# A change to a kernel

A Trainium2 kernel in Tile for eight cores. Each change is traced through the code before it is run; then its result is given, and at the end why.

## The inputs

The reference program's inputs, by name, type and shape, before any split over the cores:

~~~text
x: bfloat16 [128, 64, 128]
ctx_1024: bfloat16 [128, 64, 128]
L0_attn_Wq: bfloat16 [128, 1024]
L0_attn_bq: bfloat16 [1024]
L0_attn_Wk: bfloat16 [128, 1024]
L0_attn_bk: bfloat16 [1024]
L0_attn_Wv: bfloat16 [128, 1024]
L0_attn_bv: bfloat16 [1024]
L0_attn_Wproj: bfloat16 [1024, 128]
L0_attn_bproj: bfloat16 [128]
L0_attn_wq_feat: bfloat16 [64, 32]
L0_attn_wk_feat: bfloat16 [64, 32]
L0_xattn_Wq: bfloat16 [128, 128]
L0_xattn_bq: bfloat16 [128]
L0_xattn_Wk: bfloat16 [128, 128]
L0_xattn_bk: bfloat16 [128]
L0_xattn_Wv: bfloat16 [128, 128]
L0_xattn_bv: bfloat16 [128]
L0_xattn_Wo: bfloat16 [128, 128]
L0_xattn_bo: bfloat16 [128]
L0_ffn_W_fc: bfloat16 [512, 128]
L0_ffn_ln_w: bfloat16 [512]
L0_ffn_ln_b: bfloat16 [512]
L0_ffn_W_proj: bfloat16 [128, 512]
~~~

## The kernel

This version passes the check below.

~~~python
from functools import cache
import ml_dtypes
import numpy as np
from concourse import mybir
from concourse.libnrt import (PhysicalAddress, get_dma_mask_from_physical, logical_to_physical_core_id)
F32 = mybir.dt.float32
BF = mybir.dt.bfloat16
ACT = mybir.ActivationFunctionType
ALU = mybir.AluOpType
AX = mybir.AxisListType
_C = ("core_a", "core_b", "hbm")
def input_shard_spec():
    return {"x": (_C, None, None), "ctx_1024": (_C, None, None)}
@cache
def _routes():
    res = []
    for par in (0, 1):
        phys = [logical_to_physical_core_id(lg, par, trn_type="TRN2") for lg in range(128)]
        m = {}
        for lg, ph in enumerate(phys):
            c = lg - lg % 8
            tot = sum(bin(get_dma_mask_from_physical(phys[c + r], phys[c])).count("1") for r in range(1, 8))
            m[ph] = (lg % 8, PhysicalAddress.from_phys(phys[c]), get_dma_mask_from_physical(ph, phys[c]), tot)
        res.append(m)
    return res
def _tables():
    p = np.arange(128)
    cols = {}
    cols["idn"] = np.eye(128)
    cols["cen"] = np.eye(128) - 1.0 / 128
    cols["par2"] = (p[:, None] // 64 == np.arange(2)[None])
    cols["jh"] = (p[:, None] // 8 % 4 == np.arange(4)[None])
    cols["jm"] = -1.0 * (p[:, None] % 4 == np.arange(4)[None])
    cols["tm"] = -1e-6 * (p[:, None] // 16 == np.arange(4)[None])
    cols["mh"] = -0.5 * np.ones((128, 4))
    g = np.arange(16)
    cols["hm"] = ((np.arange(4)[:, None] == g[None] // 4)[None] & (p[:, None, None] // 32 == g[None, None] % 4)).reshape(128, 64)
    c = np.arange(8)
    cols["vm"] = (g[None, None] == (2 * c[None, :] + p[:, None] // 64)[:, :, None]).reshape(128, 128)
    cols["hb"] = (p[:, None] // 8 == g[None])
    cols["hh"] = (p[:, None] // 8 == p[None] // 8)
    cols["sel"] = (p[:, None, None] % 32 == (2 * np.arange(2)[:, None] + np.arange(128)[None] // 64)[None]).reshape(128, 256)
    off, o = {}, 0
    for k, v in cols.items():
        off[k] = (o, o + v.shape[1])
        o += v.shape[1]
    tab = np.concatenate([v.astype(np.float32) for v in cols.values()], axis=1).astype(ml_dtypes.bfloat16)
    return tab, off
def kernel(tc, ins, outs):
    nc = tc.nc
    out = outs[0]
    NOSYNC = mybir.DependencyInfo(mybir.DependencyClass.NoSync, mybir.DependencyReason.DATA)
    V, S, P, T = nc.vector, nc.scalar, nc.gpsimd, nc.tensor
    from contextlib import ExitStack
    with ExitStack() as st:
        cst = st.enter_context(tc.sbuf_pool(name="cst", bufs=1))
        big = st.enter_context(tc.sbuf_pool(name="big", bufs=1))
        hp = st.enter_context(tc.sbuf_pool(name="hp", bufs=2))
        up = st.enter_context(tc.sbuf_pool(name="up", bufs=4))
        psp = [st.enter_context(tc.psum_pool(name=f"psp{i}", bufs=n)) for i, n in enumerate((3, 3, 2))]
        cur = [0]
        chain = {}
        def ps(shape=(128, 512), dt=F32, pool=None):
            return psp[cur[0] if pool is None else pool].tile(list(shape), dt, tag="ps", name="ps")
        def dep(a, b):
            tc.add_manual_dep(a, b.name, NOSYNC, reason="order")
        def mm(key, o, l, r, start=True, stop=True, chk=False):
            i = T.matmul(o, lhsT=l, rhs=r, start=start, stop=stop, skip_group_check=chk)
            i = i.ins
            if key is not None:
                k = id(key)
                if k in chain:
                    dep(i, chain[k][1])
                chain[k] = (key, i)
            return i
        def tr(o, i, idn):
            return T.transpose(o, i, idn)
        blk = tc.block(name="main", schedule_with_timeline_sim=True)
        blk.__enter__()
        S.preload_act_table_set("natural_log_exp_and_others")
        xin = ins["x"][:, :, :].rearrange("b s d -> (b s) d")
        cin = ins["ctx_1024"][:, :, :].rearrange("b s d -> (b s) d")
        x_nat = big.tile([128, 8, 128], BF, name="x_nat")
        c_nat = big.tile([128, 8, 128], BF, name="c_nat")
        wk_n = big.tile([128, 1024], BF, name="wk_n")
        wq_n = big.tile([128, 1024], BF, name="wq_n")
        wv_n = big.tile([128, 1024], BF, name="wv_n")
        wp_n = big.tile([128, 8, 128], BF, name="wp_n")
        rows = cst.tile([64, 128], BF, name="rows")
        rows2 = cst.tile([64, 128], BF, name="rows2")
        wf = cst.tile([128, 2, 32], BF, name="wf")
        xw = big.tile([128, 4, 128], BF, name="xw")
        wfc = big.tile([128, 4, 128], BF, name="wfc")
        wpr = big.tile([128, 512], BF, name="wpr")
        tab_np, off = _tables()
        NT = tab_np.shape[1]
        tab_d = nc.inline_tensor(tab_np, name="tab_d")
        tab = cst.tile([128, NT], BF, name="tab")
        cut = off["hh"][0]
        xv = xin.rearrange("(t p) d -> p t d", p=128)
        R_BQ, R_BK, R_XQ, R_XK, R_BV, R_BP, R_XV, R_XO, R_LW, R_LB, NR = 0, 8, 16, 17, 18, 26, 27, 28, 29, 33, 37
        P.memset(rows[:], 0.0)
        P.memset(rows2[:], 0.0)
        def rowload(eng, nm, r0, n):
            eng.dma_start(out=(rows if r0 < R_BV else rows2)[r0:r0 + n, :], in_=ins[nm][:].rearrange("(r f) -> r f", r=n))
        nc.sync.dma_start(out=wk_n[:], in_=ins["L0_attn_Wk"][:, :])
        nc.scalar.dma_start(out=tab[:, 0:cut], in_=tab_d[:, 0:cut])
        for qi, nm in ((1, "L0_attn_wk_feat"), (0, "L0_attn_wq_feat")):
            for j in range(2):
                P.dma_start(out=wf[64 * j:64 * j + 64, qi, :], in_=ins[nm][:, :])
        nc.sync.dma_start(out=x_nat[:], in_=xv)
        nc.scalar.dma_start(out=wq_n[:], in_=ins["L0_attn_Wq"][:, :])
        nc.sync.dma_start(out=c_nat[:], in_=cin.rearrange("(t p) d -> p t d", p=128))
        rowload(nc.scalar, "L0_attn_bq", R_BQ, 8)
        rowload(nc.scalar, "L0_attn_bk", R_BK, 8)
        for i, nm in enumerate(("L0_xattn_Wq", "L0_xattn_Wk", "L0_xattn_Wv", "L0_xattn_Wo")):
            nc.sync.dma_start(out=xw[:, i, :], in_=ins[nm][:, :])
        rowload(nc.scalar, "L0_xattn_bq", R_XQ, 1)
        rowload(nc.scalar, "L0_xattn_bk", R_XK, 1)
        nc.sync.dma_start(out=tab[:, cut:NT], in_=tab_d[:, cut:NT])
        nc.sync.dma_start(out=wp_n[:], in_=ins["L0_attn_Wproj"][:, :].rearrange("(c p) d -> p c d", p=128))
        nc.sync.dma_start(out=wv_n[:], in_=ins["L0_attn_Wv"][:, :])
        rowload(nc.sync, "L0_attn_bv", R_BV, 8)
        rowload(nc.sync, "L0_attn_bproj", R_BP, 1)
        rowload(nc.sync, "L0_xattn_bv", R_XV, 1)
        rowload(nc.sync, "L0_xattn_bo", R_XO, 1)
        nc.sync.dma_start(out=wfc[:], in_=ins["L0_ffn_W_fc"][:, :].rearrange("(c p) d -> p c d", p=128))
        nc.sync.dma_start(out=wpr[:], in_=ins["L0_ffn_W_proj"][:, :])
        rowload(nc.sync, "L0_ffn_ln_w", R_LW, 4)
        rowload(nc.sync, "L0_ffn_ln_b", R_LB, 4)
        def tb(nm):
            return tab[:, off[nm][0]:off[nm][1]]
        E = cst.tile([64, 4, 4, 128], BF, name="E")
        P.tensor_copy(out=E[:].rearrange("k t g (j f) -> k (t g j) f", f=32),
                      in_=tab[0:64, 0:64].unsqueeze(2).to_broadcast([64, 64, 32]))
        idn, cen, par2 = tb("idn"), tb("cen"), tb("par2")
        hm = tb("hm").rearrange("p (g h) -> p g h", g=4)
        vm, hb, hh = tb("vm").rearrange("p (c h) -> p c h", c=8), tb("hb"), tb("hh")
        sel = tb("sel").rearrange("p (a m) -> p a m", a=2)
        f0, f1 = off["jh"][0], off["mh"][1]
        tabf = cst.tile([128, f1 - f0], F32, name="tabf")
        V.tensor_copy(out=tabf[:], in_=tab[:, f0:f1])
        jh, jm, tm, mhalf = (tabf[:, off[k][0] - f0:off[k][1] - f0] for k in ("jh", "jm", "tm", "mh"))
        EB = cst.tile([128, 4, 128], BF, name="EB")
        P.memset(EB[:], 0.0)
        BO = cst.tile([128, 128], BF, name="BO")
        P.memset(BO[:], 0.0)
        L0 = cst.tile([128, 128], BF, name="L0")
        P.memset(L0[:], 0.0)
        P.memset(L0[0:1, :], 1.0)
        bvbd = big.tile([128, 8, 65], BF, name="bvbd")
        onesc = cst.tile([128, 128], BF, name="onesc")
        P.memset(onesc[:], -1.0)
        ones32 = cst.tile([128, 128], F32, name="ones32")
        P.memset(ones32[:], 1.0)
        RT, mx = [], []
        for H in range(2):
            r_ = cst.tile([128, 128], BF, name=f"RT{H}")
            P.memset(r_[64:128, :], 1.0)
            RT.append(r_)
            m_ = cst.tile([128, 4, 4, 32], BF, name=f"mx{H}")
            P.memset(m_[:], 0.0)
            mx.append(m_)
        vaug = big.tile([128, 16, 8, 9], BF, name="vaug")
        P.memset(vaug[:], 1.0)
        wc = big.tile([128, 4, 130], BF, name="wc")
        P.memset(wc[:], 1.0)
        PARTS = [(0, 0, 4), (1, 0, 2), (1, 2, 2)]
        z3s = {}
        for k, n in (((0, 0), 4), ((1, 0), 2), ((1, 2), 2)):
            z3s[k] = big.tile([128, n, 129], F32, name=f"z3_{k[0]}{k[1]}")
            P.memset(z3s[k][:, :, 128:129], 128e-5 ** 0.5)
        epsc = cst.tile([128, 1], F32, name="epsc")
        P.memset(epsc[:], 1e-5)
        every = [big.tile([128, 7, 128 * n], BF, name=f"every{i}") for i, (_, _, n) in enumerate(PARTS)]
        dni, ksi, rti, lnx, xwi = [], [], [], [], []
        late, lastpow = [None], [None]
        def evac(o, i, on):
            i = (S.copy if on == "S" else V.tensor_copy)(out=o, in_=i)
            if on == "V":
                late[0] = i.ins
        def trans8(src_of, n=8):
            p = ps((128, n, 128), BF)
            for i in range(n):
                tr(p[:, i, :], src_of(i), idn)
            return p
        xT = big.tile([128, 1024], BF, name="xT")
        wT = {}
        def wtrans(nm, wn):
            p = trans8(lambda i: wn[:, 128 * i:128 * i + 128])
            w = big.tile([128, 8, 128], BF, name="wT" + nm)
            (S.copy if nm == "v" else V.tensor_copy)(out=w[:], in_=p[:])
            wT[nm] = w
        def xtrans(H):
            p = trans8(lambda i: x_nat[:, 4 * H + i, :], 4)
            (V.tensor_copy if H else S.copy)(out=xT[:].rearrange("d (t p) -> d t p", t=8)[:, 4 * H:4 * H + 4], in_=p[:])
        wkf = big.tile([128, 512], BF, name="wkf")
        wqf = big.tile([128, 512], BF, name="wqf")
        def fold(nm, qi, dst):
            for j in range(2):
                p = ps((128, 8, 32))
                sl = slice(64 * j, 64 * j + 64)
                for c in range(8):
                    mm(None, p[:, c, :], wT[nm][sl, c, :], wf[sl, qi, :])
                (V.tensor_copy if j else S.copy)(out=dst[:].rearrange("d (c j f) -> d j c f", c=8, j=2)[:, j], in_=p[:])
        cols = cst.tile([128, 64], F32, name="cols")
        colb = cst.tile([128, 64], BF, name="colb")
        bqk = cst.tile([128, 4], F32, name="bqk")
        bqi = []
        cq = cst.tile([128, 64], BF, name="cq")
        xqk = cst.tile([128, 2], F32, name="xqk")
        def rowcols():
            p = ps((128, 64), BF)
            tr(p[:], rows[:], idn[0:64, 0:64])
            V.tensor_copy(out=xqk[:], in_=p[:, R_XQ:R_XK + 1])
            V.tensor_copy(out=cq[:], in_=p[:])
        def qkbias():
            p = ps()
            for c in range(8):
                for j in range(2):
                    i = 2 * (c % 2) + j
                    sl = slice(64 * j, 64 * j + 64)
                    o = p[32 * i:32 * i + 32, c // 2:c // 2 + 1]
                    mm(p, o, wf[sl, 0, :], cq[sl, R_BQ + c:R_BQ + c + 1], True, False)
                    mm(p, o, wf[sl, 1, :], cq[sl, R_BK + c:R_BK + c + 1], False, True)
            bqi.append(V.tensor_copy(out=bqk[:], in_=p[:, 0:4]).ins)
        def smallcols():
            p = ps((128, 64), BF)
            tr(p[:], rows2[:], idn[0:64, 0:64])
            V.tensor_copy(out=cols[:], in_=p[:])
            V.tensor_copy(out=colb[:], in_=p[:])
        Mh = big.tile([128, 16, 128], BF, name="Mh")
        bvi = []
        def mprep():
            wpm = cst.tile([128, 8], F32, name="wpm")
            dep(V.tensor_reduce(out=wpm[:], in_=wp_n[:], axis=AX.X, op=ALU.add).ins, xwi[0])
            P.tensor_scalar(out=wpm[:], in0=wpm[:], scalar1=1.0 / 128, scalar2=None, op0=ALU.mult)
            wp_c = big.tile([128, 8, 128], BF, name="wp_c")
            bvi.append(P.tensor_tensor(out=wp_c[:], in0=wp_n[:], in1=wpm[:].unsqueeze(2).to_broadcast([128, 8, 128]),
                                          op=ALU.subtract).ins)
            return wp_c
        def mprep2(wp_c):
            for j in range(2):
                for hf in range(2):
                    p = ps((128, 4, 128))
                    for i in range(4):
                        c = 4 * hf + i
                        mm(None, p[:, i, :], wT["v"][64 * j:64 * j + 64, c, :], wp_c[64 * j:64 * j + 64, c, :])
                    dst = Mh[:].rearrange("d (c j) o -> d j c o", j=2)[:, j, 4 * hf:4 * hf + 4, :]
                    (V.tensor_copy if hf else S.copy)(out=dst, in_=p[:])
        def bprep(wp_c):
            P.tensor_tensor(out=bvbd[:, :, 0:64].rearrange("p c (t h) -> p c t h", t=4),
                            in0=colb[:, R_BV:R_BV + 8].unsqueeze(2).unsqueeze(3).to_broadcast([128, 8, 4, 16]),
                            in1=vm.unsqueeze(2).to_broadcast([128, 8, 4, 16]), op=ALU.mult)
            P.tensor_copy(out=bvbd[:, :, 64], in_=colb[:, R_BV:R_BV + 8])
            p = ps()
            for c in range(8):
                mm(p, p[0:65, 0:128], bvbd[:, c, :], wp_c[:, c, :], c == 0, c == 7, True)
            mm(p, p[64:65, 0:128], colb[:, R_BP:R_BP + 1], cen, False, True, True)
            V.tensor_tensor(out=EB[0:64], in0=p[0:64, 0:128].unsqueeze(1).to_broadcast([64, 4, 128]),
                            in1=tm[0:64].unsqueeze(2).to_broadcast([64, 4, 128]), op=ALU.mult)
            S.copy(out=EB[64:65], in_=p[64:65, 0:128].unsqueeze(1).to_broadcast([1, 4, 128]))
        xwT = big.tile([128, 4, 128], BF, name="xwT")
        cT = big.tile([128, 1024], BF, name="cT")
        KT = big.tile([128, 16, 64], BF, name="KT")
        Kbd = big.tile([128, 16, 4, 64], BF, name="Kbd")
        WQ, WK, WV, WO = range(4)
        bq_s = cst.tile([128, 1], F32, name="bq_s")
        sm = 8.0 ** -0.5
        def xprep():
            p = trans8(lambda i: xw[:, i, :], 3)
            xwi.append(V.tensor_copy(out=xwT[:, 0:3, :], in_=p[:]).ins)
        def xprep_o():
            p = ps()
            mm(None, p[:, 0:128], xw[:, WO, :], cen)
            V.tensor_copy(out=xwT[:, WO, :], in_=p[:, 0:128])
        def cprep():
            p = trans8(lambda i: c_nat[:, i, :])
            V.tensor_copy(out=cT[:].rearrange("d (t p) -> d t p", t=8), in_=p[:])
        def kproj():
            for hf in range(2):
                p = ps()
                mm(None, p[:], xwT[:, WK, :], cT[:, 512 * hf:512 * hf + 512])
                S.activation(out=KT[:, 8 * hf:8 * hf + 8, :].rearrange("p b k -> p (b k)"), in_=p[:], func=ACT.Identity,
                             bias=xqk[:, 1:2], scale=1.0)
        flag = cst.tile([1, 1], mybir.dt.int32, name="flag")
        qb = cst.tile([1, 1], F32, name="qb")
        def gram():
            p = ps()
            mm(None, p[:, 0:128], xwT[:, WQ, :], xwT[:, WQ, :])
            gm = cst.tile([128, 128], F32, name="gm")
            st2 = cst.tile([128, 2], F32, name="st2")
            V.tensor_tensor(out=gm[:], in0=p[:, 0:128], in1=hh, op=ALU.mult)
            V.tensor_reduce(out=st2[:, 0:1], in_=gm[:], axis=AX.X, op=ALU.add, apply_absolute_value=True)
            V.tensor_tensor(out=st2[:, 1:2], in0=xqk[:, 0:1], in1=xqk[:, 0:1], op=ALU.mult)
            st2b = cst.tile([128, 2], BF, name="st2b")
            V.tensor_scalar(out=st2b[:], in0=st2[:], scalar1=1.01, scalar2=None, op0=ALU.mult)
            return st2b
        def gram2(st2b):
            p = ps((128, 2, 128))
            for i in range(2):
                mm(None, p[0:1, i, :], st2b[:, i:i + 1], idn)
            m2 = cst.tile([1, 2], F32, name="mq2")
            V.tensor_reduce(out=m2[:], in_=p[0:1], axis=AX.X, op=ALU.max)
            V.tensor_scalar(out=qb[:], in0=m2[:, 0:1], scalar1=143.0 / 88.0, scalar2=m2[:, 1:2], op0=ALU.mult, op1=ALU.add)
        def scorebound():
            ksq = cst.tile([128, 1024], BF, name="ksq")
            kt = KT[:].rearrange("p b k -> p (b k)")
            for hf in range(2):
                sl = slice(512 * hf, 512 * hf + 512)
                ki = V.tensor_tensor(out=ksq[:, sl], in0=kt[:, sl], in1=kt[:, sl], op=ALU.mult)
            dep(ksi[0], ki.ins)
            p = ps((128, 8, 16))
            for t in range(8):
                mm(None, p[:, t, :], ksq[:, 128 * t:128 * t + 128], hb)
            st1 = cst.tile([128, 1], F32, name="st1")
            st1b = cst.tile([128, 1], BF, name="st1b")
            V.tensor_reduce(out=st1[:], in_=p[:].rearrange("p t h -> p (t h)"), axis=AX.X, op=ALU.max)
            V.tensor_scalar(out=st1b[:], in0=st1[:], scalar1=1.01, scalar2=None, op0=ALU.mult)
            return st1b
        def scorebound2(st1b):
            p = ps()
            mm(None, p[0:1, 0:128], st1b[:], idn)
            m1 = cst.tile([1, 1], F32, name="mk1")
            V.tensor_reduce(out=m1[:], in_=p[0:1, 0:128], axis=AX.X, op=ALU.max)
            (V.tensor_scalar(out=flag[:], in0=m1[:], scalar1=qb[:], scalar2=4900.0 / 11.0, op0=ALU.mult,
                                       op1=ALU.is_le).ins)
        def kbd():
            P.tensor_scalar(out=bq_s[:], in0=xqk[:, 0:1], scalar1=sm, scalar2=None, op0=ALU.mult)
            for hf in range(2):
                for j in range(4):
                    dep(V.tensor_scalar(out=Kbd[:, 8 * hf:8 * hf + 8, j, :], in0=KT[:, 8 * hf:8 * hf + 8, :],
                                        scalar1=jh[:, j:j + 1], scalar2=None, op0=ALU.mult).ins, late[0])
        def xprep2():
            for hf in range(2):
                p = ps((128, 8, 8, 8))
                for i in range(8):
                    b = 8 * hf + i
                    for jj in range(2):
                        mm(None, p[64 * jj:64 * jj + 64, i], cT[:, 64 * b:64 * b + 64],
                           xwT[:, WV, :].rearrange("c (g j d) -> c j g d", g=8, j=2)[:, jj])
                evac(vaug[:, 8 * hf:8 * hf + 8, :, 0:8], p[:], "VS"[hf])
            p = ps()
            mm(p, p[0:1, 0:128], colb[:, R_XO:R_XO + 1], cen, True, False)
            mm(p, p[0:1, 0:128], colb[:, R_XV:R_XV + 1], xwT[:, WO, :], False, True)
            V.tensor_copy(out=BO[0:1, :], in_=p[0:1, 0:128])
        cb = cst.tile([128, 128], F32, name="cb")
        hmn = cst.tile([128, 128], F32, name="hmn")
        def fprep():
            asum = cst.tile([128, 2], F32, name="asum")
            for i, w in ((0, wfc[:].rearrange("p c d -> p (c d)")), (1, wpr[:])):
                ja = up.tile([128, 512], BF, name="ja")
                S.activation(out=ja[:], in_=w, func=ACT.Abs, accum_out=asum[:, i:i + 1])
            return asum
        def fprep1(asum):
            p = ps()
            mm(None, p[:, 0:2], ones32[:], asum[:])
            thr = cst.tile([128, 2], F32, name="thr")
            nth = cst.tile([128, 2], F32, name="nth")
            V.tensor_scalar(out=thr[:], in0=p[:, 0:2], scalar1=0.5 / 65536, scalar2=0.5e-6, op0=ALU.mult, op1=ALU.add)
            V.tensor_scalar(out=nth[:], in0=thr[:], scalar1=-1.0, scalar2=None, op0=ALU.mult)
            return thr, nth
        def fprep1b(tn):
            thr, nth = tn
            tern = []
            for i, w in ((0, wfc[:].rearrange("p c d -> p (c d)")), (1, wpr[:])):
                a = cst.tile([128, 512], BF, name=f"ta{i}")
                b = cst.tile([128, 512], BF, name=f"tb{i}")
                q = cst.tile([128, 512], BF, name=f"tq{i}")
                dep(V.tensor_scalar(out=a[:], in0=w, scalar1=thr[:, i:i + 1], scalar2=None, op0=ALU.is_gt).ins, late[0])
                dep(V.tensor_scalar(out=b[:], in0=w, scalar1=nth[:, i:i + 1], scalar2=None, op0=ALU.is_lt).ins, late[0])
                P.tensor_tensor(out=q[:], in0=a[:], in1=b[:], op=ALU.subtract)
                tern.append(q)
            return tern
        wfpT = big.tile([128, 8, 128], BF, name="wfpT")
        wfT, wpT = wfpT[:, 0:4, :].rearrange("d c h -> d (c h)"), wfpT[:, 4:8, :]
        wpc = big.tile([128, 4, 128], BF, name="wpc")
        lnbb = cst.tile([128, 4, 128], BF, name="lnbb")
        def fprep2(tern):
            p = trans8(lambda i: tern[i // 4][:, 128 * (i % 4):128 * (i % 4) + 128])
            p2 = ps()
            for c in range(4):
                mm(None, p2[:, c:c + 1], tern[1][:, 128 * c:128 * c + 128], onesc[:, 0:1])
            return p, p2
        def fprep2b(pp):
            p, p2 = pp
            V.tensor_copy(out=wfpT[:], in_=p[:])
            wbar = cst.tile([128, 4], F32, name="wbar")
            V.tensor_scalar(out=wbar[:], in0=p2[:, 0:4], scalar1=1.0 / 128, scalar2=None, op0=ALU.mult)
            bc = [128, 4, 128]
            P.tensor_tensor(out=wpc[:], in0=wpT, in1=wbar[:].unsqueeze(2).to_broadcast(bc), op=ALU.add)
            P.tensor_tensor(out=wc[:, :, 0:128], in0=wpc[:], in1=cols[:, R_LW:R_LW + 4].unsqueeze(2).to_broadcast(bc), op=ALU.mult)
            P.tensor_copy(out=lnbb[:], in_=colb[:, R_LB:R_LB + 4].unsqueeze(2).to_broadcast(bc))
        def fprep3():
            p = ps()
            for c in range(4):
                mm(p, p[:, 0:128], onesc[:], wc[:, c, 0:128], c == 0, c == 3)
            V.tensor_copy(out=hmn[:], in_=p[:, 0:128])
            p = ps()
            for c in range(4):
                mm(p, p[:, 0:128], lnbb[:, c, :], wpc[:, c, :], c == 0, c == 3)
            V.tensor_copy(out=cb[:], in_=p[:, 0:128])
        def rsqrt(v, nm, n=4, eps=None):
            y = hp.tile([128, n], F32, name=f"rs_y{nm}{n}")
            if eps is not None:
                P.tensor_scalar(out=v[:], in0=v[:], scalar1=eps, scalar2=None, op0=ALU.add)
            lastpow[0] = P.tensor_tensor(out=y[:], in0=v[:], in1=mhalf[:, 0:n], op=ALU.pow).ins
            return y
        def lnstat(zs, n):
            ss = hp.tile([128, n], F32, name=f"lss{n}")
            for u in range(n):
                junk = up.tile([128, 129], BF, name="lj3")
                if n == 4:
                    V.scalar_tensor_tensor(out=junk[:], in0=zs[:, u, :], scalar=1.0 / 128, in1=zs[:, u, :], op0=ALU.mult,
                                           op1=ALU.mult, accum_out=ss[:, u:u + 1])
                    continue
                S.activation(out=junk[:], in_=zs[:, u, :], func=ACT.Square, scale=128.0 ** -0.5,
                             accum_out=ss[:, u:u + 1])
            return rsqrt(ss, "l", n)
        def lnmul(zs, rs, dst, n=4):
            n = dst.shape[1]
            V.tensor_tensor(out=dst, in0=zs, in1=rs[:].unsqueeze(2).to_broadcast([128, n, 128]), op=ALU.mult)
        def lnorm(zs, dst, act):
            ss = hp.tile([128, 4], F32, name="lsn")
            for u in range(4):
                junk = up.tile([128, 128], BF, name="lj")
                S.activation(out=junk[:], in_=zs[:, u, :], func=ACT.Square, scale=128.0 ** -0.5, accum_out=ss[:, u:u + 1])
            if act:
                rs = hp.tile([128, 4], F32, name="lrs")
                S.activation(out=rs[:], in_=ss[:], func=ACT.Ln, bias=epsc[:], scale=1.0)
                lnx.append(S.activation(out=rs[:], in_=rs[:], func=ACT.Exp, scale=-0.5).ins)
            else:
                rs = rsqrt(ss, "l", 4, 1e-5)
            lnmul(zs[:], rs, dst)
        kp = big.tile([128, 8, 512], BF, name="kp")
        qp = big.tile([128, 4, 1024], BF, name="qp")
        GT = big.tile([128, 16, 16, 32], BF, name="GT")
        CP = big.tile([128, 16, 4, 128], BF, name="CP")
        x1T, x1s, x2s, qns, QTs, KSs, Rs, xcs, x2Ts, x2cs, gTs, FY, Oss = ([None] * 2 for _ in range(13))
        Sps, zos, sqs, ycs = {}, {}, {}, []
        last_exp = [None]
        def attn_k(H, ts=range(4)):
            for tH in ts:
                t = 4 * H + tH
                p = ps()
                mm(None, p[:], xT[:, 128 * t:128 * t + 128], wkf[:])
                ki = S.activation(out=kp[:, t, :], in_=p[:], func=ACT.Exp)
                if H and tH:
                    dep(ki.ins, lnx[-1])
        def attn_q(H, gs=range(4)):
            T0 = 512 * H
            for g in gs:
                p = ps()
                mm(None, p[:], wqf[:, 128 * g:128 * g + 128], xT[:, T0:T0 + 512])
                S.activation(out=qp[:, g, T0:T0 + 512], in_=p[:], func=ACT.Exp, bias=bqk[:, g:g + 1], scale=1.0)
        def attn_g(H, on, tHs=range(4)):
            for tH in tHs:
                t = 4 * H + tH
                for par in range(2):
                    p = ps()
                    sl = slice(64 * par, 64 * par + 64)
                    mm(None, p[:], x_nat[sl, t, :], kp[sl, t, :])
                    evac(GT[:, 2 * t + par].rearrange("d h f -> d (h f)"), p[:], on[2 * tH + par])
        def attn_ks(H):
            p = ps((128, 8, 4))
            for tH in range(4):
                for g in range(4):
                    mm(None, p[:, 2 * tH:2 * tH + 2, g], kp[:, 4 * H + tH, 128 * g:128 * g + 128], par2)
            KS = hp.tile([128, 8, 4, 16], BF, name="KS")
            ksi.append(V.tensor_tensor(out=KS[:], in0=p[:].unsqueeze(3).to_broadcast([128, 8, 4, 16]),
                                       in1=hm.unsqueeze(1).to_broadcast([128, 8, 4, 16]), op=ALU.mult).ins)
            KSs[H] = KS
        def attn_d(H):
            T0, KS = 512 * H, KSs[H]
            p = ps((128, 4, 16))
            for b in range(8):
                par = b % 2
                for g in range(4):
                    mm(p, p[64 * par:64 * par + 64, b // 2, :], qp[:, g, T0 + 64 * b:T0 + 64 * b + 64], KS[:, b, g, :],
                       g == 0, g == 3)
            dn = hp.tile([128, 64], F32, name="dn")
            (V.tensor_scalar(out=dn[:], in0=p[:].rearrange("p t h -> p (t h)"), scalar1=1e-6, scalar2=None,
                                       op0=ALU.add).ins)
            R = hp.tile([128, 64], BF, name="R")
            with nc.allow_low_precision(reason="bf16 operand"):
                dni.append(V.reciprocal(out=R[:], in_=dn[:]).ins)
            Rs[H] = R
        def attn_rt(H):
            R = Rs[H]
            p = ps((64, 128), BF)
            tr(p[:], R[:], idn)
            rti.append(V.tensor_copy(out=RT[H][0:64, :], in_=p[:]).ins)
        def attn_e(H):
            T0 = 512 * H
            qn = hp.tile([128, 4, 512], BF, name="qn")
            for g in range(4):
                p = ps((128, 4, 128))
                for tH in range(4):
                    mm(None, p[:, tH, :], E[:, tH, g, :], RT[H][0:64, :])
                V.tensor_tensor(out=qn[:, g, :], in0=qp[:, g, T0:T0 + 512], in1=p[:].rearrange("p t k -> p (t k)"),
                                op=ALU.mult)
            qns[H] = qn
        def attn_c(H, on, bs=range(8)):
            for b in bs:
                bb = 8 * H + b
                p = ps((128, 4, 128))
                for g in range(4):
                    for i in range(4):
                        mm(None, p[32 * i:32 * i + 32, g, :], GT[:, bb, 4 * g + i, :], Mh[:, 4 * g + i, :])
                evac(CP[:, bb], p[:], on[b])
        def attn_z1(H):
            zos[H] = z = ps((128, 4, 128))
            for tH in range(4):
                t = 4 * H + tH
                mm(z, z[:, tH, :], xT[:, 128 * t:128 * t + 128], cen, tH == 0, False, True)
                mm(z, z[:, tH, :], RT[H][:], EB[:, tH, :], False, False, True)
        def attn_z(H):
            qn, z = qns[H], zos[H]
            for tH in range(4):
                for g in range(4):
                    for par in range(2):
                        b = 2 * tH + par
                        mm(z, z[64 * par:64 * par + 64, tH, :], qn[:, g, 64 * b:64 * b + 64], CP[:, 8 * H + b, g, :],
                           False, g == 3, True)
            x1 = hp.tile([128, 4, 128], BF, name="x1")
            lnorm(z, x1[:], True)
            x1s[H] = x1
        def attn_t(H):
            x1 = x1s[H]
            p = trans8(lambda i: x1[:, i, :], 4)
            xt = hp.tile([128, 4, 128], BF, name="x1T")
            V.tensor_copy(out=xt[:].rearrange("d u p -> d p u"), in_=p[:].rearrange("d t k -> d (t k)").rearrange("d (p u) -> d p u", u=4))
            x1T[H] = xt
        def xattn_q(H):
            p = ps()
            mm(None, p[:].rearrange("d (p u) -> d p u", u=4), xwT[:, WQ, :], x1T[H][:].rearrange("d u p -> d p u"))
            QT = hp.tile([128, 8, 64], BF, name="QT")
            S.activation(out=QT[:].rearrange("p b q -> p (b q)"), in_=p[:], func=ACT.Identity, bias=bq_s[:], scale=sm)
            QTs[H] = QT
        nmxs = [None, None]
        def xattn_m(H, safe):
            QT = QTs[H]
            if not safe:
                for dp in range(2):
                    for r in range(4):
                        A = ps((128, 2, 4, 64))
                        rs = slice(32 * r, 32 * r + 32)
                        for i in range(2):
                            for par in range(2):
                                b = 4 * dp + 2 * i + par
                                mm(None, A[64 * par:64 * par + 64, i].rearrange("p j k -> p (j k)"), QT[rs, b, :],
                                   Kbd[rs, 8 * H + b].rearrange("p j k -> p (j k)"))
                        V.tensor_reduce(out=mx[H][:, 2 * dp:2 * dp + 2, r, 0:4], in_=A[:], axis=AX.X, op=ALU.max)
                p = trans8(lambda i: mx[H][:, i].rearrange("p r j -> p (r j)"), 4)
                nmx = hp.tile([128, 512], BF, name="nmx")
                V.tensor_scalar(out=nmx[:], in0=p[:].rearrange("m t q -> m (t q)"), scalar1=-1.0, scalar2=None, op0=ALU.mult)
                nmxs[H] = nmx
        def xattn_s(H, rp, safe):
                QT, nmx = QTs[H], nmxs[H]
                Sp = [ps((128, 8, 64)), ps((128, 8, 64))]
                prs = [(r, rp % 2) for r in (2 * (rp // 2), 2 * (rp // 2) + 1)]
                if not safe:
                    for Si, (r, jp) in zip(Sp, prs):
                        rs = slice(32 * r, 32 * r + 32)
                        mm(Si, Si[:].rearrange("p b q -> p (b q)"), sel[rs, jp, :], nmx[rs, :], True, False, True)
                for b in range(8):
                    for Si, (r, jp) in zip(Sp, prs):
                        rs = slice(32 * r, 32 * r + 32)
                        mm(Si, Si[:, b, :], Kbd[rs, 8 * H + b, 2 * jp:2 * jp + 2, :].rearrange("p j k -> p (j k)"),
                           QT[rs, b, :], safe, True, not safe)
                Sps[H, rp] = []
                for Si, (r, jp) in zip(Sp, prs):
                    Pt = up.tile([128, 8, 64], BF, name="Pt")
                    ei = S.activation(out=Pt[:].rearrange("p b q -> p (b q)"), in_=Si[:].rearrange("p b q -> p (b q)"),
                                      func=ACT.Exp)
                    last_exp[0] = ei.ins
                    Sps[H, rp].append((2 * r + jp, Pt))
        def xattn_pv(H, rp):
                if rp == 0:
                    Oss[H] = [ps((128, 4, 8, 9), pool=2), ps((128, 4, 8, 9), pool=2)]
                Os = Oss[H]
                for pr, Pt in Sps[H, rp]:
                    for b in range(8):
                        for jj in range(2):
                            sl = slice(64 * jj, 64 * jj + 64)
                            mm(None, Os[jj][64 * (b % 2):64 * (b % 2) + 64, b // 2, pr, :], Pt[sl, b, :],
                               vaug[sl, 8 * H + b, pr, :])
        def xattn_c(H):
            Os = Oss[H]
            xc = hp.tile([128, 4, 128], BF, name="xc")
            xcs[H] = xc
            for jj in range(2):
                rc = up.tile([128, 4, 8], F32, name="rc")
                V.reciprocal(out=rc[:], in_=Os[jj][:, :, :, 8])
                V.tensor_tensor(out=xc[:].rearrange("p t (g j d) -> p j t g d", g=8, j=2)[:, jj], in0=Os[jj][:, :, :, 0:8],
                                in1=rc[:].unsqueeze(3).to_broadcast([128, 4, 8, 8]), op=ALU.mult)
        def xattn_t(H):
            xc = xcs[H]
            p = trans8(lambda i: xc[:, i, :], 4)
            xcT = hp.tile([128, 4, 128], BF, name="xcT")
            V.tensor_copy(out=xcT[:].rearrange("d u p -> d p u"), in_=p[:].rearrange("d t k -> d (t k)").rearrange("d (p u) -> d p u", u=4))
            xcs[H] = xcT
        def xattn_o1(H):
            zos[H] = z = ps((128, 4, 128))
            for u in range(4):
                mm(z, z[:, u, :], x1T[H][:, u, :], cen, u == 0, False, True)
                mm(z, z[:, u, :], L0[:], BO[:], False, False, True)
        def xattn_o2(H):
            xcT, z = xcs[H], zos[H]
            for u in range(4):
                mm(z, z[:, u, :], xcT[:, u, :], xwT[:, WO, :], False, True, True)
            x2 = hp.tile([128, 4, 128], BF, name="x2")
            lnorm(z, x2[:], H == 0)
            x2s[H] = x2
        def ffn_t(H):
            x2 = x2s[H]
            p = trans8(lambda i: x2[:, i, :], 4)
            x2T = hp.tile([128, 512], BF, name="x2T")
            xi = V.tensor_copy(out=x2T[:].rearrange("d (u p) -> d u p", u=4), in_=p[:])
            while H and ycs:
                dep(ycs.pop(), xi.ins)
            x2Ts[H] = x2T
            gTs[H] = hp.tile([128, 4, 512], BF, name="gT")
        def ffn_c(H):
            x2cs[H] = hp.tile([128, 4, 128], F32, name="x2c")
            i = P.tensor_tensor(out=x2cs[H][:], in0=x2s[H][:], in1=cb[:].unsqueeze(1).to_broadcast([128, 4, 128]), op=ALU.add)
            if H:
                dep(i.ins, lastpow[0])
        def ffn_h(H, cs):
            x2T, gT = x2Ts[H], gTs[H]
            for c in cs:
                p = ps()
                mm(None, p[:], wfT[:, 128 * c:128 * c + 128], x2T[:])
                gi = S.activation(out=gT[:, c, :], in_=p[:], func=ACT.Gelu)
                dep(gi.ins, last_exp[0])
                sqs[H, c] = hp.tile([128, 512], BF, name=f"sq{c}")
                e = ("PPVV", "PVSS")[H][c]
                if e != "S":
                    (V if e == "V" else P).tensor_tensor(out=sqs[H, c][:], in0=gT[:, c, :], in1=gT[:, c, :], op=ALU.mult)
            for c in cs:
                if H and c >= 2:
                    S.activation(out=sqs[H, c][:], in_=gT[:, c, :], func=ACT.Square)
        def ffn_y(H):
            gT = gTs[H]
            Ys = [ps((128, 2, 256)) for _ in range(2)]
            for c in range(4):
                for u in range(4):
                    Y = Ys[u // 2]
                    mm(Y, Y[:, u % 2, 0:129], gT[:, c, 128 * u:128 * u + 128], wc[:, c, 0:129], c == 0 and u % 2 == 0, False, True)
            for c in range(4):
                for u in range(4):
                    Y = Ys[u // 2]
                    mm(Y, Y[:, u % 2, 129:130], sqs[H, c][:, 128 * u:128 * u + 128], wc[:, c, 128:129], False, c == 3, True)
            FY[H] = Ys
        def ffn_z1(H):
            Ys = FY[H]
            ss = hp.tile([128, 4, 2], F32, name="ss")
            for w in range(2):
                V.tensor_scalar(out=ss[:, 2 * w:2 * w + 2, :], in0=Ys[w][:, :, 128:130], scalar1=1.0 / 512, scalar2=None, op0=ALU.mult)
            vv = hp.tile([128, 4], F32, name="vv")
            V.tensor_tensor(out=vv[:], in0=ss[:, :, 0], in1=ss[:, :, 0], op=ALU.mult)
            vi = V.scalar_tensor_tensor(out=vv[:], in0=ss[:, :, 1], scalar=1e-5, in1=vv[:], op0=ALU.add, op1=ALU.subtract)
            rs = rsqrt(vv, "f")
            yc = hp.tile([128, 4, 128], F32, name="yc")
            for u in range(4):
                yi = V.scalar_tensor_tensor(out=yc[:, u, :], in0=hmn[:], scalar=ss[:, u, 0:1], in1=Ys[u // 2][:, u % 2, 0:128],
                                            op0=ALU.mult, op1=ALU.add)
                dep(yi.ins, vi.ins)
                if H == 0 and u:
                    ycs.append(yi.ins)
            return rs, yc
        def ffn_z2(H, us, vy):
            (vv, yc), x2c = vy, x2cs[H]
            n = len(us)
            z3 = z3s[H, us[0]]
            for i, u in enumerate(us):
                V.scalar_tensor_tensor(out=z3[:, i, 0:128], in0=yc[:, u, :], scalar=vv[:, u:u + 1],
                                       in1=x2c[:, u, :], op0=ALU.mult, op1=ALU.add)
            return z3[:, :, 0:128], lnstat(z3, n)
        def ffn_z3(H, u0, zr):
            lnmul(zr[0], zr[1], x3[H, u0][:])
        oview = out[:, :, :].rearrange("b s d -> (b s) d").rearrange("(r h p u) d -> p r h u d", r=8, h=2, u=4)
        def send(cc, i):
            H, u0, n = PARTS[i]
            src = x3[H, u0]
            mine = src[:].rearrange("p u d -> p (u d)")
            for arm in tc.SwitchCoreId([mybir.EngineType.Pool, mybir.EngineType.SP], n=256):
                rank, dst, mask, tot = _routes()[arm.node_id_4 & 1][arm.pa.phys]
                if rank == 0:
                    nc.sync.dma_start(out=oview[:, 0, H, u0:u0 + n], in_=src[:])
                    cc.wait_inc(cc.sems[i], tot, acquire=[every[i][:]])
                    nc.sync.dma_start(out=oview[:, 1:8, H, u0:u0 + n].rearrange("p r u d -> p r (u d)"), in_=every[i][:])
                else:
                    cc.remote_dma(every[i][:, rank - 1], mine, remote_sem=cc.sems[i], local_sem=cc.sems[3], pid=dst.pnc,
                                  routing_id=dst.rid, dma_engine_mask=mask)
                    if i == 2:
                        cc.wait_inc(cc.sems[3], 3 * bin(mask).count("1"), acquire_for_writing=[x[:] for x in x3.values()],
                                    block_collective=True)
        x3 = {(H, u0): big.tile([128, n, 128], BF, name=f"x3_{H}{u0}") for H, u0, n in PARTS}
        A, B, C = 0, 1, 2
        def at(pool, f, *a):
            cur[0] = pool
            return f(*a)
        with tc.manual_schedule(engines={mybir.EngineType.PE}):
            at(A, wtrans, "k", wk_n)
            at(A, fold, "k", 1, wkf)
            at(B, xtrans, 0)
            at(B, wtrans, "q", wq_n)
            at(A, attn_k, 0, (0, 1))
            at(B, fold, "q", 0, wqf)
            at(A, attn_k, 0, (2, 3))
            at(C, rowcols)
            at(C, cprep)
            at(B, qkbias)
            at(A, attn_q, 0, (0,))
            at(C, xprep)
            at(A, attn_q, 0, (1,))
            at(C, kproj)
            at(A, attn_q, 0, (2,))
            st2b = at(B, gram)
            at(A, attn_q, 0, (3,))
            at(A, attn_ks, 0)
            at(B, gram2, st2b)
            st1b = at(C, scorebound)
            at(A, attn_g, 0, "SSSSSVSV", (0,))
            at(A, attn_d, 0)
            at(C, scorebound2, st1b)
            wp_c = at(B, mprep)
            at(B, wtrans, "v", wv_n)
            at(A, attn_g, 0, "SSSSSVSV", (1, 2, 3))
            at(B, xtrans, 1)
            at(B, mprep2, wp_c)
            at(C, smallcols)
            at(C, xprep_o)
        blk.__exit__(None, None, None)
        def body(safe, cc):
            with tc.block(name=f"body{int(safe)}", schedule_with_timeline_sim=True):
                cc.rebase()
                with tc.manual_schedule(engines={mybir.EngineType.PE}):
                    at(A, attn_rt, 0)
                    at(A, attn_e, 0)
                    at(C, bprep, wp_c)
                    at(A, attn_c, 0, "SVSVSVSV")
                    at(A, attn_z1, 0)
                    at(B, attn_k, 1, (0,))
                    at(A, attn_z, 0)
                    at(B, attn_k, 1, (1, 2, 3))
                    kbd()
                    at(C, xprep2)
                    at(B, attn_q, 1, (0, 1))
                    at(A, attn_t, 0)
                    at(B, attn_q, 1, (2, 3))
                    at(A, xattn_q, 0)
                    at(B, attn_ks, 1)
                    at(B, attn_g, 1, "SVSVVVVV", (0,))
                    at(A, xattn_m, 0, safe)
                    at(A, xattn_s, 0, 0, safe)
                    at(B, attn_d, 1)
                    at(B, attn_g, 1, "SVSVVVVV", (1,))
                    at(A, xattn_s, 0, 1, safe)
                    at(C, xattn_pv, 0, 0)
                    at(B, attn_rt, 1)
                    at(B, attn_g, 1, "SVSVVVVV", (2,))
                    at(B, attn_e, 1)
                    at(A, xattn_s, 0, 2, safe)
                    at(C, xattn_pv, 0, 1)
                    at(B, attn_g, 1, "SVSVVVVV", (3,))
                    at(A, xattn_s, 0, 3, safe)
                    at(C, xattn_pv, 0, 2)
                    at(B, attn_c, 1, "SVSVSVSV", (0, 1, 2, 3))
                    at(C, xattn_pv, 0, 3)
                    at(A, xattn_c, 0)
                    asum = fprep()
                    at(B, attn_c, 1, "SVSVSVSV", (4, 5, 6, 7))
                    at(B, attn_z1, 1)
                    at(B, attn_z, 1)
                    at(A, xattn_t, 0)
                    tn = at(A, fprep1, asum)
                    tern = fprep1b(tn)
                    at(A, xattn_o1, 0)
                    at(A, xattn_o2, 0)
                    at(B, attn_t, 1)
                    at(B, xattn_q, 1)
                    fprep2b(at(A, fprep2, tern))
                    at(A, xattn_o1, 1)
                    at(A, ffn_t, 0)
                    at(A, fprep3)
                    ffn_c(0)
                    at(B, xattn_m, 1, safe)
                    at(B, xattn_s, 1, 0, safe)
                    at(B, xattn_s, 1, 1, safe)
                    at(C, xattn_pv, 1, 0)
                    at(B, xattn_s, 1, 2, safe)
                    at(C, xattn_pv, 1, 1)
                    at(B, xattn_s, 1, 3, safe)
                    at(C, xattn_pv, 1, 2)
                    at(C, xattn_pv, 1, 3)
                    at(A, ffn_h, 0, (0, 1))
                    at(B, xattn_c, 1)
                    at(B, xattn_t, 1)
                    at(A, ffn_h, 0, (2, 3))
                    at(B, xattn_o2, 1)
                    at(A, ffn_y, 0)
                    v0 = ffn_z1(0)
                    at(B, ffn_t, 1)
                    ffn_c(1)
                    at(B, ffn_h, 1, (0, 1, 2, 3))
                    ffn_z3(0, 0, ffn_z2(0, range(4), v0))
                    at(C, ffn_y, 1)
                    v1 = ffn_z1(1)
            send(cc, 0)
            with tc.block(name=f"tail{int(safe)}", schedule_with_timeline_sim=True):
                z1a = ffn_z2(1, (0, 1), v1)
                ffn_z3(1, 0, z1a)
                z1b = ffn_z2(1, (2, 3), v1)
            send(cc, 1)
            with tc.block(name=f"end{int(safe)}", schedule_with_timeline_sim=True):
                ffn_z3(1, 2, z1b)
            send(cc, 2)
        ok = nc.values_load(flag[0:1, 0:1], min_val=0, max_val=1)
        with tc.collective(replica_groups=[list(range(8))], shared_outs=[e[:] for e in every], sems=4) as cc:
            cc.wait_entry_barrier(synchronizes=[e[:] for e in every])
            with tc.If(ok > 0) as cmp:
                body(True, cc)
            with cmp.Else():
                body(False, cc)
~~~

## The check

Each version is built for the chip and then run in the instruction-level simulator with its race detector on. The run must end, and the outputs must be finite and agree with the reference within bounds. A version can fail by a data race, a semaphore race, a deadlock, NaN or inf, wrong values, a read of memory that it has not written, or a refusal by the build. The simulator fills memory that was never written with NaN and refuses most reads of bytes that still belong to an earlier tile. Tile gives a tile its slot at its first write; tiles of one tag take their slots in the order in which the code first writes them, while other ready work may be reordered; a deadlock over slots is found when the kernel is built.

## Change 1, to the kernel above

~~~diff
--- before.py
+++ after.py
@@ -63,6 +63,8 @@
         def ps(shape=(128, 512), dt=F32, pool=None):
             return psp[cur[0] if pool is None else pool].tile(list(shape), dt, tag="ps", name="ps")
         def dep(a, b):
+            if b is None:
+                return
             tc.add_manual_dep(a, b.name, NOSYNC, reason="order")
         def mm(key, o, l, r, start=True, stop=True, chk=False):
             i = T.matmul(o, lhsT=l, rhs=r, start=start, stop=stop, skip_group_check=chk)
@@ -722,33 +724,37 @@
             at(A, attn_ks, 0)
             at(B, gram2, st2b)
             st1b = at(C, scorebound)
-            at(A, attn_g, 0, "SSSSSVSV", (0,))
+            at(A, attn_g, 0, "SSVSVSVS", (0,))
             at(A, attn_d, 0)
             at(C, scorebound2, st1b)
             wp_c = at(B, mprep)
-            at(B, wtrans, "v", wv_n)
-            at(A, attn_g, 0, "SSSSSVSV", (1, 2, 3))
-            at(B, xtrans, 1)
-            at(B, mprep2, wp_c)
             at(C, smallcols)
             at(C, xprep_o)
+            at(B, wtrans, "v", wv_n)
+            at(A, attn_g, 0, "SSVSVSVS", (1, 2, 3))
+            at(A, attn_rt, 0)
+            at(B, mprep2, wp_c)
+            at(B, xtrans, 1)
+            at(A, attn_e, 0)
+            at(C, bprep, wp_c)
+            at(A, attn_c, 0, "SVSVSVSV")
+            at(A, attn_z1, 0)
+            at(B, attn_k, 1, (0,))
+            at(A, attn_z, 0)
+            at(B, attn_k, 1, (1, 2, 3))
+            kbd()
+            at(C, xprep2)
+            asum = fprep()
+            at(B, attn_q, 1, (0, 1))
         blk.__exit__(None, None, None)
         def body(safe, cc):
+            late[0] = None
             with tc.block(name=f"body{int(safe)}", schedule_with_timeline_sim=True):
                 cc.rebase()
                 with tc.manual_schedule(engines={mybir.EngineType.PE}):
-                    at(A, attn_rt, 0)
-                    at(A, attn_e, 0)
-                    at(C, bprep, wp_c)
-                    at(A, attn_c, 0, "SVSVSVSV")
-                    at(A, attn_z1, 0)
-                    at(B, attn_k, 1, (0,))
-                    at(A, attn_z, 0)
-                    at(B, attn_k, 1, (1, 2, 3))
-                    kbd()
-                    at(C, xprep2)
-                    at(B, attn_q, 1, (0, 1))
+                    tn = at(C, fprep1, asum)
                     at(A, attn_t, 0)
+                    tern = fprep1b(tn)
                     at(B, attn_q, 1, (2, 3))
                     at(A, xattn_q, 0)
                     at(B, attn_ks, 1)
@@ -757,6 +763,7 @@
                     at(A, xattn_s, 0, 0, safe)
                     at(B, attn_d, 1)
                     at(B, attn_g, 1, "SVSVVVVV", (1,))
+                    fprep2b(at(C, fprep2, tern))
                     at(A, xattn_s, 0, 1, safe)
                     at(C, xattn_pv, 0, 0)
                     at(B, attn_rt, 1)
@@ -770,21 +777,17 @@
                     at(B, attn_c, 1, "SVSVSVSV", (0, 1, 2, 3))
                     at(C, xattn_pv, 0, 3)
                     at(A, xattn_c, 0)
-                    asum = fprep()
                     at(B, attn_c, 1, "SVSVSVSV", (4, 5, 6, 7))
                     at(B, attn_z1, 1)
                     at(B, attn_z, 1)
                     at(A, xattn_t, 0)
-                    tn = at(A, fprep1, asum)
-                    tern = fprep1b(tn)
+                    at(A, fprep3)
                     at(A, xattn_o1, 0)
                     at(A, xattn_o2, 0)
                     at(B, attn_t, 1)
                     at(B, xattn_q, 1)
-                    fprep2b(at(A, fprep2, tern))
                     at(A, xattn_o1, 1)
                     at(A, ffn_t, 0)
-                    at(A, fprep3)
                     ffn_c(0)
                     at(B, xattn_m, 1, safe)
                     at(B, xattn_s, 1, 0, safe)
~~~

### Trace

Step 1, the diff in order.
- `dep`: returns without an edge when `b is None`.
- `attn_g(0)` evacuation letters become "SSVSVSVS"; these choose the engine, and a V also sets `late[0]`.
- `smallcols` and `xprep_o` (pool C) move ahead of `wtrans "v"`; `xtrans 1` moves after `mprep2`.
- Into block main go `attn_rt 0`, `attn_e 0`, `bprep`, `attn_c 0`, `attn_z1 0`, `attn_k 1`, `attn_z 0`, `kbd`, `xprep2`, `fprep` and `attn_q 1 (0,1)`.
- `body` sets `late[0] = None` and loses those calls.
- `fprep1` moves from pool A to C and opens the body; `fprep1b` follows `attn_t 0`.
- `fprep2` moves to pool C after `attn_g 1 (1,)`; `fprep3` moves after `xattn_t 0`, still in A.

Step 2, the manual edges. Could an edge now name an instruction of another block or branch? `kbd` calls `dep(..., late[0])` in main; there the last V evacuation is `attn_c 0` with b=7 ("SVSVSVSV"), also in main and issued earlier. `attn_k` with H=1 and tH=1..3 uses `lnx[-1]`; `attn_z 0` has just appended it through `lnorm(z, x1[:], True)`, and tH=0, which runs before it, makes no edge because of `if H and tH`. In the body `fprep1b` uses `late[0]`. Between the reset and that call stand `fprep1` and `attn_t`, and neither calls `evac`, so the value is None and the new guard returns. The second body call resets again, so no edge runs from Else into If. The edges on `last_exp`, `lastpow` and `ycs` are set inside the same body before use. What the guard drops is an ordering preference between V instructions; `thr`, `nth` and `wfc` still carry tracked dependencies.

Step 3, values used before they are written, in main's new order. `bprep` needs `colb` (`smallcols`, earlier), `wp_c` (`mprep`, earlier), and `vm`, `cen`, `tm`. `attn_rt 0` needs `Rs[0]`, from `attn_d 0`, earlier. `attn_e` reads `RT[0][0:64]`, E and `qp` of H=0, all four g of which are issued. `attn_c 0` needs GT for bb 0..7, written by `attn_g` over tH 0 and then 1,2,3, and `Mh`, written by `mprep2` over all j and hf. `attn_z1` reads the full RT[0]: rows 0..63 from `attn_rt`, rows 64..127 from the memset to 1. It also reads EB, memset and then written by `bprep`. `attn_k 1` needs xT columns 512..1023; `xtrans 1` precedes it. `xprep2` needs `xwT[:, WO]`, and `xprep_o` precedes it. `smallcols` reads rows2, whose memset and DMAs stand above. Every producer comes first.

Step 4, the new letters. `on[2 * tH + par]` reaches index 7 of an eight-character string. V and S may both read PSUM and write SBUF in BF. Legal.

Step 5, PSUM slots with PE in code order (A=3, B=3, C=2). Could PE stand on a slot whose release needs a later PE instruction? In main, `attn_z1 0` holds one A bank; the next A allocation after `attn_z 0` is `attn_t` in the body, while `attn_k 1` runs in B. `xprep2` takes three C tiles in turn, each freed by its own copy. Its last tile takes BO's two matmuls, whose operands exist.

In the body, `fprep1` takes one C bank, freed by `thr`. `fprep2` takes both C banks, p and p2, and its only inputs are `tern` and `onesc`. `fprep2b` frees p through `wfpT` and p2 through `wbar`; neither needs later PE work. Then `xattn_pv 0 0` takes the two C banks for Oss and holds them until `xattn_c 0`. C allocations between those two: none, since the later `xattn_pv 0` calls write the same Oss and the other calls there use A and B. `fprep3` is in A after `xattn_c 0`, and its two tiles come in turn. It needs `wc`, `wpc` and `lnbb`, made by Pool from `fprep2b`, long before.

Afterwards A holds z of `xattn_o1 0`, freed at `xattn_o2 0`, then z of `xattn_o1 1` until `xattn_o2 1`; `ffn_t 0` and `ffn_h 0` share the other two. `ffn_y 0` asks for two after `xattn_o2 1`. At most three banks are live, so no cycle.

Step 6, tiles crossing the branch. `x1` of H=0 lives in `hp` (2 slots), written in main and read by `attn_t 0` in both If and Else. Its slot therefore stays held through the If. There the body writes one more x1 (H=1) into the other slot, and its last reader, `attn_t 1`, is inside the branch. In Else the third x1 can take that freed slot. The printed calls need no more than two at once.

`qn`, `KS`, `dn`, `R`, `lsn` and `lrs` of H=0 now end inside main, which eases their tags. `asum` is in `cst` with one slot, written once and read in both branches; previously it was allocated twice, so nothing overwrites it between. `thr`, `nth`, `ta`, `tb` and `tq` are still made per branch, with all readers inside the branch.

Step 7, data shared across branches. `Kbd`, `vaug`, `BO`, `bq_s`, EB and kp for H=1 are now written once. Does a body overwrite any of them? CP and GT get only H=1 indices (8..15) in the body, qp only g=2,3 of H=1, and `RT[1]` is separate. `mx` is fully rewritten in its `r` and `0:4` entries. The second branch finds intact inputs.

Step 8, engines and PSUM flags. `fprep` on S writes `ja` (up, 4 slots, two tiles) and `asum` columns 0 and 1. The fp32 matmul `ones32` × `asum` writes two columns in a C bank instead of an A bank. Each `fprep2` p2 column is a closed single matmul, so a cleared has_written bit costs nothing: as the Trainium skill states for PSUM, `first_mm` clears bits, not data. z of `attn_z1 0` accumulates in its own bank, and neighbouring `attn_k 1` writes land in pool B, so no open group is cleared.

Step 9, the collective. The moved work touches neither `every` nor `x3`; `cc.wait_entry_barrier`, the sends and `cc.wait_inc` are unaltered. `flag` is written in main by `scorebound2`, before `values_load`.

Step 10, space. No tile name or shape is new, so no pool grows.

Step 11, weighing. No fault was found. The riskiest new access is `x1s[0]`, carried from main into both branches; `x1 = hp.tile(...)` under two buffers, with only one further x1 per branch, closes it. Next is `fprep2`'s use of both C banks, closed by `fprep2b` preceding `xattn_pv 0 0`. The remaining doubt is scheduling across blocks that the printed lines do not show. The forecast is a pass.

Verdict before the run: it passes the check (chance of passing: 86 in 100).

### Result

The version passed the check.

## Why change 1 passed

A near version deadlocked:

~~~text
concourse.bass_interp.DeadlockException: Deadlock detected!
Core 0, ins I-881, BassTileConditionalBlock from kernel.py::823 deadlocked waiting for instruction I-1417, InstTensorCopy from kernel.py::179 to start in instruction I-881
Core 0, ins I-5582, BassTilePoolBoundary (release boundary of pool psp2) from kernel.py::55 deadlocked waiting for instruction I-3414, InstMatmult from kernel.py::68 to complete in instruction I-5582
Core 0, ins I-5582, BassTilePoolBoundary (release boundary of pool psp2) from kernel.py::55 deadlocked waiting for instruction I-1929, InstMatmult from kernel.py::68 to complete in instruction I-5582
[cut]
~~~

From that version to this one:

~~~diff
--- before.py
+++ after.py
@@ -64,4 +64,6 @@
             return psp[cur[0] if pool is None else pool].tile(list(shape), dt, tag="ps", name="ps")
         def dep(a, b):
+            if b is None:
+                return
             tc.add_manual_dep(a, b.name, NOSYNC, reason="order")
         def mm(key, o, l, r, start=True, stop=True, chk=False):
@@ -747,4 +749,5 @@
         blk.__exit__(None, None, None)
         def body(safe, cc):
+            late[0] = None
             with tc.block(name=f"body{int(safe)}", schedule_with_timeline_sim=True):
                 cc.rebase()
~~~

The weak point is `late[0]`, a Python variable that outlives the blocks. The change moves `kbd`, `attn_c 0` and `xprep2` into main and puts `fprep1b` ahead of every `evac` of the body. `fprep1b` calls `dep(..., late[0])`, so without a reset its edge reaches outside its own arm. In the first `body` call `late[0]` would hold `xprep2`'s V copy from main; in the second it would hold the last V evacuation of the If arm, `attn_c 1` at b=7. An instruction of Else would then wait for one that belongs to If.

`late[0] = None` empties it in each `body` call, and `if b is None: return` makes no edge. Those two places are all that the near version lacks. Its message has a `BassTileConditionalBlock` waiting for an `InstTensorCopy` "to start" inside that same conditional, which fits; kernel.py::179 is the copy in `evac`, the only function that fills `late[0]`, though the message does not say which of its copies I-1417 is. The waits at the release of psp2 are likely consequences.

The starting kernel was protected by order: in each arm `attn_c` ran before `kbd` and before `fprep1b`, so `late[0]` always named a copy of that arm. The rule comes from the code and the message.

On a chip. No chip run of this version is shown, and a pass in the simulator leaves that open.

The trace in hindsight. The forecast was right. Step 2 decided it: it follows `late[0]` to None at `fprep1b` and says that the second reset lets no edge run from Else into If; the near run bears that out. Some side remarks are false. Step 5, "its only inputs are `tern` and `onesc`": the transposes also read `idn`, made long before. Step 6, "`qn`, `KS`, `dn`, `R`, `lsn` and `lrs` of H=0 now end inside main": `KS` and `dn` are last read in `attn_d`, which already stood in main, and `xattn_o2 0`, through `lnorm`, still makes an `lsn` and an `lrs` of H=0 in each arm. Step 11 ranks `x1s[0]` as the riskiest access, where the near run shows the stale edge to be the fatal one. The pass settles the doubt about scheduling across blocks for the build and the simulator. Step 11's doubt rested on unprinted scheduler behaviour.

To carry over. When calls move between a shared block and a body that is traced once per If and Else arm, follow every Python variable that carries an instruction for a manual dependency, and check that at each use it names an instruction of the same arm or is cleared on entry.
